# A change to a kernel

A Trainium2 kernel in Tile for eight cores. Each change is traced through the code before it is run; then its result is given, and at the end why.

## The inputs

From the reference program:

~~~python
kernel_name = 'mk_early_fusion_d1_tok_img768_r4_2cabc1'
~~~

The reference program's inputs, by name, type and shape, before any split over the cores:

~~~text
x: bfloat16 [8, 3, 96, 96]
txt: bfloat16 [8, 512, 192]
L0_tok_W: bfloat16 [192, 768]
L0_tok_b: bfloat16 [192]
L0_attn_Wq: bfloat16 [192, 192]
L0_attn_Wk: bfloat16 [192, 192]
L0_attn_Wv: bfloat16 [192, 192]
L0_attn_Wo: bfloat16 [192, 192]
L0_attn_gammas: bfloat16 [3]
L0_attn_gn_weight: bfloat16 [192]
L0_attn_gn_bias: bfloat16 [192]
L0_ffn_router_w: bfloat16 [16, 192]
L0_ffn_w1: bfloat16 [192, 3072]
L0_ffn_w2: bfloat16 [3072, 192]
~~~

## The kernel

This version passes the check below.

~~~python
import numpy as np
import ml_dtypes
from concourse import bass, mybir
from concourse.libnrt import get_dma_mask_from_physical, logical_to_physical_core_id, PhysicalAddress
BF = mybir.dt.bfloat16
F32 = mybir.dt.float32
AF = mybir.ActivationFunctionType
OP = mybir.AluOpType
AX = mybir.AxisListType
L = 548
NB = 5
D = 192
NW = 24
NP = 36
EPS = 1e-5
CA = 384
PS = bass.MemoryType.PSUM
def input_shard_spec():
    ax = ("core_a", "core_b", "hbm")
    return {"x": (ax, None, None, None), "txt": (ax, None, None)}
def _expert(w):
    return w if w < 8 else 8 + (w - 8) // 2
def kernel(tc, ins, outs):
    nc = tc.nc
    V, S, G, T, SP = nc.vector, nc.scalar, nc.gpsimd, nc.tensor, nc.sync
    out = outs[0]
    x = ins["x"]
    with (
        tc.tile_pool(name="const", bufs=1) as cp,
        tc.tile_pool(name="sb", bufs=3) as sb,
        tc.tile_pool(name="sbT", bufs=8) as sbT,
        tc.tile_pool(name="psS", bufs=3, space=PS) as psS,
        tc.tile_pool(name="psT", bufs=2, space=PS) as psT,
        tc.tile_pool(name="psO", bufs=1, space=PS) as psO,
        tc.tile_pool(name="psY", bufs=1, space=PS) as psY,
        tc.tile_pool(name="psX", bufs=1, space=PS) as psX,
    ):
        def bank(pool, dt=F32):
            return pool.tile([128, 512 if dt == F32 else 1024], dt, name="bank")
        ntmp = [0]
        def tmp(dt=F32):
            ntmp[0] += 1
            return bank((psO, psY)[ntmp[0] % 2], dt)
        def order(inst, prev):
            tc.add_manual_dep(inst.ins, prev.ins.name,
                              mybir.DependencyInfo(mybir.DependencyClass.NoSync, mybir.DependencyReason.DATA),
                              reason="order")
        pe_prev = [None]
        def pch(inst):
            if pe_prev[0] is not None:
                order(inst, pe_prev[0])
            pe_prev[0] = inst
            return inst
        ident = cp.tile([128, 128], BF, name="ident")
        h = cp.tile([128, NB, D], BF, name="h")
        hN = cp.tile([128, 4, D], BF, name="hN")
        wqk = cp.tile([128, 3, D], BF, name="wqk")
        wst = cp.tile([96, 2, 2, D], BF, name="wst")
        wtok = cp.tile([96, 2, 768], BF, name="wtok")
        patch = cp.tile([128, 768], BF, name="patch")
        patchT = cp.tile([128, 6, 128], BF, name="patchT")
        bb = cp.tile([NP, D], BF, name="bb")
        gam = cp.tile([128, 3], BF, name="gam")
        gnp = cp.tile([96, 2, 2], BF, name="gnp")
        rw = cp.tile([16, D], BF, name="rw")
        w1 = cp.tile([128, 2, 3072], BF, name="w1")
        w2 = cp.tile([128, NW, D], BF, name="w2")
        dist = cp.tile([128, L], F32, name="dist")
        dec = cp.tile([128, 3, L], F32, name="dec")
        sel = cp.tile([96, 2, 2, 96], BF, name="sel")
        vmask = cp.tile([128, 4, 128], BF, name="vmask")
        vone = cp.tile([128, 3 * 65], F32, name="vone")
        hd = lambda t: (96 * t + np.arange(96)) // 64
        sel_np = np.zeros((96, 2, 2, 96), np.float32)
        for t in range(2):
            for u in range(2):
                sel_np[:, t, u, :] = hd(t)[:, None] == hd(u)[None, :]
        vm_np = np.zeros((128, 4, 128), np.float32)
        for b in range(4):
            for i in range(5):
                if b < i:
                    vm_np[:, b, 36 + i] = 1.0
        vo_np = np.zeros((128, 3, 65), np.float32)
        vo_np[0:36, :, 64] = 1.0
        sel_d = nc.inline_tensor(sel_np.reshape(96, -1).astype(ml_dtypes.bfloat16), name="sel_c")
        vm_d = nc.inline_tensor(vm_np.reshape(128, -1).astype(ml_dtypes.bfloat16), name="vm_c")
        vo_d = nc.inline_tensor(vo_np.reshape(128, -1), name="vo_c")
        def wload(eng, k, name):
            eng.dma_start(out=wst[:, k, :, :], in_=ins[name][:, :].rearrange("(z p) d -> p z d", p=96))
        def xload(eng, i, c):
            eng.dma_start(out=patch[6 * i:6 * i + 6, 256 * c:256 * c + 256].rearrange("j (r q) -> j r q", r=16),
                          in_=x[0, c, 16 * i:16 * i + 16, :].rearrange("r (j q) -> j r q", q=16))
        S.preload_act_table_set("natural_log_exp_and_others")
        SP.dma_start(out=h[:, 0:4, :], in_=ins["txt"][0, :, :].rearrange("(p s) d -> p s d", s=4))
        SP.dma_start(out=wqk[:, 0, :], in_=ins["L0_attn_Wq"][0:128, :])
        SP.dma_start(out=wqk[:, 1, :], in_=ins["L0_attn_Wk"][0:128, :])
        SP.dma_start(out=wqk[0:64, 2, :], in_=ins["L0_attn_Wq"][128:192, :])
        SP.dma_start(out=wqk[64:128, 2, :], in_=ins["L0_attn_Wk"][128:192, :])
        wload(SP, 0, "L0_attn_Wv")
        S.dma_start(out=wtok[:], in_=ins["L0_tok_W"][:, :].rearrange("(z p) d -> p z d", p=96))
        G.memset(ident[:], 1.0)
        G.affine_select(out=ident[:], in_=ident[:], pattern=[[-1, 128]], compare_op=OP.is_equal,
                        fill=0.0, base=0, channel_multiplier=1)
        G.dma_start(out=gam[:], in_=ins["L0_attn_gammas"][:].partition_broadcast(128))
        G.iota(dist[:], pattern=[[1, L]], base=0, channel_multiplier=-1, allow_small_or_imprecise_dtypes=True)
        V.memset(patch[:], 0.0)
        V.memset(h[:, 4, :], 0.0)
        for n, (i, c) in enumerate([(i, c) for i in range(6) for c in range(3)]):
            xload(G if n % 5 in (1, 3) else SP, i, c)
        SP.dma_start(out=vmask[:].rearrange("p b c -> p (b c)"), in_=vm_d[:, :])
        SP.dma_start(out=bb[:], in_=ins["L0_tok_b"][:].partition_broadcast(NP))
        SP.dma_start(out=vone[:], in_=vo_d[:, :])
        wload(SP, 1, "L0_attn_Wo")
        SP.dma_start(out=hN[:, 0:2, :], in_=ins["txt"][0, 0:256, :].rearrange("(p s) d -> p s d", s=2))
        for t in range(2):
            SP.dma_start(out=hN[64 * t:64 * t + 64, 2:4, :],
                         in_=ins["txt"][0, 256:512, :].rearrange("(s q t) d -> t q s d", s=2, t=2)[t])
        SP.dma_start(out=rw[:], in_=ins["L0_ffn_router_w"][:, :])
        SP.dma_start(out=gnp[:, 0, :], in_=ins["L0_attn_gn_weight"][:].rearrange("(t p) -> p t", p=96))
        SP.dma_start(out=gnp[:, 1, :], in_=ins["L0_attn_gn_bias"][:].rearrange("(t p) -> p t", p=96))
        SP.dma_start(out=sel[:].rearrange("p a b c -> p (a b c)"), in_=sel_d[:, :])
        SP.dma_start(out=w1[:, 0, :], in_=ins["L0_ffn_w1"][0:128, :])
        SP.dma_start(out=w1[:, 1, :], in_=ins["L0_ffn_w1"][64:192, :])
        SP.dma_start(out=w2[:, 0:8, :], in_=ins["L0_ffn_w2"][0:1024, :].rearrange("(b p) d -> p b d", p=128))
        SP.dma_start(out=w2[:, 8:24, :].rearrange("p (b s) d -> p b s d", s=2),
                     in_=ins["L0_ffn_w2"][1024:3072, :].rearrange("(b p s) d -> p b s d", p=128, s=2))
        wT = cp.tile([96, 2, 576], BF, name="wT")
        woT = cp.tile([96, 2, D], BF, name="woT")
        rwT = cp.tile([128, 2, 16], BF, name="rwT")
        wtokT = cp.tile([128, 6, D], BF, name="wtokT")
        xn = cp.tile([128, NB, D], BF, name="xn")
        xnT = cp.tile([96, 2, 640], BF, name="xnT")
        qp = [cp.tile([128, 640], BF, name=f"qp{k}") for k in range(3)]
        kA = cp.tile([128, L], BF, name="kA")
        kB = cp.tile([128, L], BF, name="kB")
        va = cp.tile([128, NB, 3, 65], BF, name="va")
        wvp = cp.tile([96, 2, 3, 65], BF, name="wvp")
        lng = cp.tile([128, 3], F32, name="lng")
        epsb = cp.tile([128, 1], F32, name="epsb")
        onesm = cp.tile([128, 2], BF, name="onesm")
        oT = cp.tile([97, 2, 640], BF, name="oT")
        V.memset(epsb[:], EPS)
        V.memset(qp[0][64:128, :], 0.0)
        V.memset(qp[1][0:64, :], 0.0)
        V.memset(qp[2][0:64, :], 0.0)
        V.memset(qp[0][0:64, L:640], 0.0)
        V.memset(qp[1][64:128, L:640], 0.0)
        V.memset(qp[2][64:128, L:640], 0.0)
        V.memset(xnT[:, :, L:640], 0.0)
        G.memset(va[:, 0:4, :, 64:65], 1.0)
        G.memset(patchT[:], 0.0)
        G.memset(wvp[:, :, :, 64:65], 0.0)
        G.memset(rwT[0:64, 1, :], 0.0)
        G.memset(onesm[:], 1.0)
        G.memset(onesm[:, 1:2], 0.0)
        G.memset(onesm[0:NP, 1:2], 1.0)
        wd = [L - 128 * i for i in range(NB)]
        sd = [cp.tile([128, 3, wd[i] + 5], F32, name=f"sd{i}") for i in range(NB)]
        pw = [128 * (4 - i) + 128 for i in range(NB)]
        P = [cp.tile([128, 3, pw[i]], BF, name=f"P{i}") for i in range(NB)]
        for i in (3, 2, 1, 0, 4):
            G.memset(sd[i][:, :, wd[i]:wd[i] + 5], -1e30)
            if i:
                G.memset(sd[i][:, :, wd[i] + i:wd[i] + i + 1], 0.0)
            G.memset(P[i][:, :, wd[i] + 5:pw[i]], 0.0)
        st = cp.tile([128, NB, 6], F32, name="st")
        mv = cp.tile([128, NB, 2], F32, name="mv")
        rs = cp.tile([128, NB], F32, name="rs")
        def ln_stats(src, blocks, st, mv, rs):
            for b in blocks:
                V.bn_stats(out=st[:, b, :], in_=src(b))
                V.bn_aggr(out=mv[:, b, :], in_=st[:, b, :])
            b0, b1 = blocks[0], blocks[-1] + 1
            S.activation(out=rs[:, b0:b1], in_=mv[:, b0:b1, 1], func=AF.Ln, bias=epsb[:, 0:1])
            return S.activation(out=rs[:, b0:b1], in_=rs[:, b0:b1], func=AF.Exp, scale=-0.5)
        def ln_apply(eng, src, dst, b, mv, rs):
            return eng.tensor_scalar(out=dst[:, b, :], in0=src(b), scalar1=mv[:, b, 0:1], scalar2=rs[:, b:b + 1],
                              op0=OP.subtract, op1=OP.mult)
        hb = lambda b: h[:, b, :]
        rexp = ln_stats(hb, [0, 1, 2, 3], st, mv, rs)
        for t in range(2):
            pt = bank(psS, BF)
            for k in range(3):
                T.transpose(out=pt[0:96, 128 * k:128 * k + 128], in_=wqk[:, k, 96 * t:96 * t + 96], identity=ident[:])
            S.copy(out=wT[:, t, 0:384], in_=pt[0:96, 0:384])
        pt = tmp(BF)
        for t in range(2):
            for z in range(2):
                T.transpose(out=pt[0:96, 192 * t + 96 * z:192 * t + 96 * z + 96], in_=wst[:, 0, z, 96 * t:96 * t + 96],
                            identity=ident[0:96, 0:96])
        wvev = S.copy(out=wT[:, :, 384:576], in_=pt[0:96, 0:384].rearrange("d (t c) -> d t c", t=2))
        for b in range(4):
            lapply = ln_apply(V, hb, xn, b, mv, rs)
        for t in range(2):
            pt = bank(psT, BF)
            for b in range(4):
                xtr = T.transpose(out=pt[0:96, 128 * b:128 * b + 128], in_=xn[:, b, 96 * t:96 * t + 96], identity=ident[:])
            last_x = (V.tensor_copy if t else S.copy)(out=xnT[:, t, NP:L].rearrange("d (p s) -> d s p", s=4),
                                                      in_=pt[0:96, 0:512].rearrange("d (s p) -> d s p", s=4))
            if t == 0:
                xev = last_x
        for z in range(2):
            pt = tmp(BF)
            for k in range(3):
                for t in range(2):
                    order(T.transpose(out=pt[:, 192 * k + 96 * t:192 * k + 96 * t + 96],
                                      in_=wtok[:, t, 128 * (3 * z + k):128 * (3 * z + k) + 128],
                                      identity=ident[0:96, 0:96]), xtr)
            order(V.tensor_copy(out=wtokT[:, 3 * z:3 * z + 3, :], in_=pt[:, 0:576].rearrange("p (k d) -> p k d", k=3)), last_x)
        order(V.tensor_scalar(out=lng[:], in0=gam[:], scalar1=1e-18, scalar2=None, op0=OP.max), lapply)
        order(S.activation(out=lng[:], in_=lng[:], func=AF.Ln), wvev)
        for hh in range(3):
            order(S.activation(out=dec[:, hh, :], in_=dist[:], func=AF.Exp, scale=lng[:, hh:hh + 1]), xev)
        G.affine_select(out=dec[:, :, 0:128], in_=dec[:, :, 0:128], pattern=[[0, 3], [1, 128]], compare_op=OP.is_ge,
                        fill=0.0, base=0, channel_multiplier=-1)
        def qk(c0, c1):
            n = c1 - c0
            for g in range(3):
                pq = bank(psS) if n > 64 else tmp()
                for t in range(2):
                    T.matmul(out=pq[:, 0:n], lhsT=wT[:, t, 128 * g:128 * g + 128], rhs=xnT[:, t, c0:c1], start=t == 0, stop=t == 1)
                if g == 0:
                    V.tensor_scalar(out=qp[0][0:64, c0:c1], in0=pq[0:64, 0:n], scalar1=0.125, scalar2=None, op0=OP.mult)
                    V.tensor_scalar(out=qp[1][64:128, c0:c1], in0=pq[64:128, 0:n], scalar1=0.125, scalar2=None, op0=OP.mult)
                elif g == 1:
                    S.copy(out=kA[:, c0:c1], in_=pq[:, 0:n])
                else:
                    S.copy(out=kB[:, c0:c1], in_=pq[:, 0:n])
                    S.mul(out=qp[2][64:128, c0:c1], in_=pq[0:64, 0:n], mul=0.125)
        def vblk(b):
            pv = tmp()
            for t in range(2):
                T.matmul(out=pv[:, 0:D], lhsT=xnT[:, t, 128 * b:128 * b + 128], rhs=wT[:, t, 384:576], start=t == 0, stop=t == 1)
            (V.tensor_copy if b % 2 else S.copy)(out=va[:, b, :, 0:64], in_=pv[:, 0:D].rearrange("p (h e) -> p h e", h=3))
        qk(NP, L)
        for b in (3, 2, 1):
            vblk(b)
        for t in range(2):
            G.tensor_copy(out=wvp[:, t, :, 0:64], in_=wT[:, t, 384:576].rearrange("p (h e) -> p h e", h=3))
        G.memset(oT[96:97, 1, :], 1.0)
        px = bank(psX)
        pt = bank(psT, BF)
        for k in range(6):
            T.transpose(out=pt[:, 128 * k:128 * k + 128], in_=patch[:, 128 * k:128 * k + 128], identity=ident[:])
        V.tensor_copy(out=patchT[:, :, 0:NP], in_=pt[:, 0:768].rearrange("p (k c) -> p k c", k=6)[:, :, 0:NP])
        pe = tmp()
        for k in range(6):
            T.matmul(out=pe[:, 0:D], lhsT=patchT[:, k, :], rhs=wtokT[:, k, :], start=k == 0, stop=k == 5)
        V.tensor_tensor(out=h[0:NP, 4, :], in0=pe[0:NP, 0:D], in1=bb[:], op=OP.add)
        ln_stats(hb, [4], st, mv, rs)
        ln_apply(V, hb, xn, 4, mv, rs)
        pt = tmp(BF)
        for t in range(2):
            T.transpose(out=pt[0:96, 128 * t:128 * t + 128], in_=xn[:, 4, 96 * t:96 * t + 96], identity=ident[:])
        S.copy(out=xnT[:, :, 0:NP], in_=pt[0:96, 0:256].rearrange("d (t c) -> d t c", t=2)[:, :, 0:NP])
        vblk(0)
        pv = tmp()
        for b in range(4):
            T.matmul(out=pv[:, 0:195], lhsT=vmask[:, b, :], rhs=va[:, b, :, :].rearrange("p h e -> p (h e)"),
                     start=b == 0, stop=False)
        for t in range(2):
            T.matmul(out=pv[:, 0:195], lhsT=xnT[:, t, 512:640], rhs=wvp[:, t, :, :].rearrange("p h e -> p (h e)"),
                     start=False, stop=t == 1)
        V.tensor_tensor(out=va[:, 4, :, :].rearrange("p h e -> p (h e)"), in0=pv[:, 0:195], in1=vone[:], op=OP.add)
        qk(0, NP)
        pt = tmp(BF)
        for t in range(2):
            for z in range(2):
                T.transpose(out=pt[0:96, 192 * t + 96 * z:192 * t + 96 * z + 96],
                            in_=wst[:, 1, z, 96 * t:96 * t + 96], identity=ident[0:96, 0:96])
        S.copy(out=woT[:], in_=pt[0:96, 0:384].rearrange("d (t c) -> d t c", t=2))
        woP = cp.tile([96, 2, D], BF, name="woP")
        G.tensor_tensor(out=woP[:], in0=woT[:], in1=gnp[:, 0, :].unsqueeze(2).broadcast_to([96, 2, D]), op=OP.mult)
        pt = tmp(BF)
        for t in range(2):
            T.transpose(out=pt[:, 16 * t:16 * t + 16], in_=rw[:, 64 * t:64 * t + 128], identity=ident[0:16, 0:16])
        S.copy(out=rwT[:, 0, :], in_=pt[:, 0:16])
        S.copy(out=rwT[64:128, 1, :], in_=pt[64:128, 16:32])
        units = [(i, hh) for i in (3, 2, 1, 0, 4) for hh in range(3)]
        nms, pTs, pos = {}, {}, {}
        def stage_a(i, hh):
            w = wd[i]
            c0 = 128 * i
            if hh == 0:
                nms[i] = cp.tile([128, 4], F32, name=f"nm{i}")
            nm = nms[i]
            kk = kB if hh == 2 else kA
            parts = [(0, w)] if w <= 512 else [(0, 274), (274, w)]
            init = 0.0 if i else -3.0e38
            for z, (a0, a1) in enumerate(parts):
                sp_ = bank(psS)
                T.matmul(out=sp_[:, 0:a1 - a0], lhsT=qp[hh][:, c0:c0 + 128], rhs=kk[:, c0 + a0:c0 + a1], start=True, stop=True)
                k = hh if z == len(parts) - 1 else 3
                V.tensor_tensor_reduce(out=sd[i][:, hh, a0:a1], in0=sp_[:, 0:a1 - a0], in1=dec[:, hh, a0:a1], scale=1.0,
                                       scalar=init, op0=OP.mult, op1=OP.max, accum_out=nm[:, k:k + 1])
                init = nm[:, 3:4]
            V.tensor_scalar(out=nm[:, hh:hh + 1], in0=nm[:, hh:hh + 1], scalar1=-1.0, scalar2=None, op0=OP.mult)
            S.activation(out=P[i][:, hh, 0:w + 5], in_=sd[i][:, hh, :], func=AF.Exp, bias=nm[:, hh:hh + 1])
        def stage_b(i, hh):
            nj = NB - i
            pt = bank(psT, BF)
            for j in range(nj):
                T.transpose(out=pt[:, 128 * j:128 * j + 128], in_=P[i][:, hh, 128 * j:128 * j + 128], identity=ident[:])
            pT = sbT.tile([128, 640], BF, name="pT")
            (V.tensor_copy if hh == 1 else S.copy)(out=pT[:, 0:128 * nj], in_=pt[:, 0:128 * nj])
            pTs[i, hh] = pT
        def stage_c(i, hh):
            nj = NB - i
            if hh == 0:
                pos[i] = bank(psO)[:, 0:195].rearrange("p (h e) -> p h e", h=3)
            pov, pT = pos[i], pTs[i, hh]
            last = i == units[-1][0]
            ch = pch if last and hh == 2 else (lambda inst: inst)
            for j in range(nj):
                ch(T.matmul(out=pov[:, hh, :], lhsT=pT[:, 128 * j:128 * j + 128], rhs=va[:, i + j, hh, :], start=j == 0, stop=j == nj - 1))
            if hh < 2:
                return
            if last:
                warm(WARM[0])
            c0 = 128 * i
            rc = sb.tile([128, 3], F32, name="rc")
            V.reciprocal(out=rc[:], in_=pov[:, :, 64])
            ob = sb.tile([128, D], BF, name="ob")
            V.tensor_tensor(out=ob[:].rearrange("p (h e) -> p h e", h=3), in0=pov[:, :, 0:64],
                            in1=rc[:].unsqueeze(2).broadcast_to([128, 3, 64]), op=OP.mult)
            oq = sb.tile([128, D], BF, name="oq")
            (V if last else G).tensor_tensor(out=oq[:], in0=ob[:], in1=ob[:], op=OP.mult)
            mc = 1 if i == 4 else 0
            def sums(k, src):
                for t in range(2):
                    ch(T.matmul(out=px[0:96, 2 * t + k:2 * t + k + 1], lhsT=src[:, 96 * t:96 * t + 96], rhs=onesm[:, mc:mc + 1],
                                start=(i, k, t) == (units[0][0], 0, 0), stop=last, skip_group_check=True))
            def flip():
                ot = bank(psY, BF)[0:96, 0:256]
                for t in range(2):
                    ch(T.transpose(out=ot[:, 128 * t:128 * t + 128], in_=ob[:, 96 * t:96 * t + 96], identity=ident[:]))
                S.copy(out=oT[0:96, :, c0:c0 + 128], in_=ot.rearrange("d (t c) -> d t c", t=2))
            if last:
                sums(0, ob)
                sums(1, oq)
                flip()
            else:
                flip()
                sums(0, ob)
                sums(1, oq)
        WARM = (8, 4, 15, 24)
        wb = [None]
        def warm(n):
            if wb[0] is None:
                wb[0] = bank(psS)
            for _ in range(n):
                pch(T.matmul(out=wb[0][:, 0:128], lhsT=ident[:], rhs=ident[:], start=True, stop=True))
        LOOK = 6
        for u in units[:LOOK]:
            stage_a(*u)
        for n, u in enumerate(units):
            if n + LOOK < len(units):
                stage_a(*units[n + LOOK])
            stage_b(*u)
            if n:
                stage_c(*units[n - 1])
        stage_c(*units[-1])
        xn2 = cp.tile([128, NB, D], BF, name="xn2")
        xn2T = cp.tile([128, 2, 512], BF, name="xn2T")
        xn2P = cp.tile([128, 2, 128], BF, name="xn2P")
        h2p = cp.tile([NP, D], F32, name="h2p")
        gsum = cp.tile([96, 2, 2], BF, name="gsum")
        m2 = cp.tile([96, 2], F32, name="m2")
        ga = cp.tile([96, 2], F32, name="ga")
        gv = cp.tile([96, 2], F32, name="gv")
        gc = cp.tile([96, 2], BF, name="gc")
        woS = cp.tile([97, 2, D], BF, name="woS")
        st2 = cp.tile([128, NB, 6], F32, name="st2")
        mv2 = cp.tile([128, NB, 2], F32, name="mv2")
        rs2 = cp.tile([128, NB], F32, name="rs2")
        nmr = cp.tile([128, NB], F32, name="nmr")
        G.memset(xn2[:, 4, :], 0.0)
        G.memset(xn2P[:, :, NP:128], 0.0)
        acb = [bank(psT) for _ in range(2)]
        acc = [acb[b % 2][:, 256 * (b // 2):256 * (b // 2) + D] for b in range(4)]
        acc4 = px[:, 64:64 + D]
        for b in range(4):
            T.matmul(out=acc[b], lhsT=ident[:], rhs=hN[:, b, :], start=b < 2, stop=False, skip_group_check=True)
        RN = 1.0 / (64.0 * L)
        V.tensor_scalar(out=gsum[:].rearrange("p t k -> p (t k)"), in0=px[0:96, 0:4], scalar1=RN, scalar2=None, op0=OP.mult)
        pr = bank(psO)[:, 0:D]
        for t in range(2):
            pch(T.matmul(out=pr, lhsT=gnp[:, 1, t:t + 1].broadcast_to([96, 128]), rhs=woT[:, t, :], start=t == 0, stop=False,
                         skip_group_check=True))
        warm(WARM[1])
        pgv = px[0:96, 32:36].rearrange("p (u k) -> p u k", u=2)
        for u in range(2):
            for t in range(2):
                pch(T.matmul(out=pgv[:, u, :], lhsT=sel[:, t, u, :], rhs=gsum[:, t, :], start=t == 0, stop=t == 1))
        pch(T.matmul(out=acc4, lhsT=ident[:], rhs=h[:, 4, :], start=True, stop=False, skip_group_check=True))
        warm(WARM[2])
        S.activation(out=m2[:], in_=pgv[:, :, 0], func=AF.Square)
        for u in range(2):
            V.scalar_tensor_tensor(out=gv[:, u:u + 1], in0=pgv[:, u, 1:2], scalar=m2[:, u:u + 1], in1=m2[:, u:u + 1],
                                   op0=OP.max, op1=OP.subtract)
        S.activation(out=gv[:], in_=gv[:], func=AF.Ln, bias=epsb[0:96, 0:1])
        S.activation(out=gv[:], in_=gv[:], func=AF.Exp, scale=-0.5)
        igc = V.scalar_tensor_tensor(out=gc[:], in0=pgv[:, :, 0], scalar=-1.0, in1=gv[:], op0=OP.mult, op1=OP.mult)
        order(V.tensor_scalar(out=woS[0:96, 0, :], in0=woP[:, 0, :], scalar1=gv[:, 0:1], scalar2=None, op0=OP.mult), igc)
        S.mul(out=woS[0:96, 1, :], in_=woP[:, 1, :], mul=gv[:, 1:2])
        for t in range(2):
            pch(T.matmul(out=pr, lhsT=gc[:, t:t + 1].broadcast_to([96, 128]), rhs=woP[:, t, :], start=False, stop=t == 1,
                         skip_group_check=True))
        S.copy(out=woS[96:97, 1, :], in_=pr[96:97, :])
        for b0, t in ((0, 0), (0, 1), (2, 0), (2, 1)):
            for b in (b0, b0 + 1):
                ot = oT[0:96 + t, t, NP:L]
                if b < 2:
                    parts = [(acc[b], ot[:, 0:256].rearrange("d (p s) -> d s p", s=2)[:, b, :])]
                else:
                    ot = ot[:, 128 * b:128 * b + 128].rearrange("d (q u) -> d u q", u=2)
                    parts = [(acc[b][64 * u:64 * u + 64, :], ot[:, u, :]) for u in range(2)]
                for o, i in parts:
                    pch(T.matmul(out=o, lhsT=i, rhs=woS[0:96 + t, t, :], start=False, stop=t == 1, skip_group_check=True))
        for t in range(2):
            pch(T.matmul(out=acc4, lhsT=oT[0:96 + t, t, 0:128], rhs=woS[0:96 + t, t, :], start=False, stop=t == 1,
                         skip_group_check=True))
        warm(WARM[3])
        def rstd(b0, b1, n=128):
            S.activation(out=rs2[0:n, b0:b1], in_=mv2[0:n, b0:b1, 1], func=AF.Ln, bias=epsb[0:n, 0:1])
            return S.activation(out=rs2[0:n, b0:b1], in_=rs2[0:n, b0:b1], func=AF.Exp, scale=-0.5)
        rexp = []
        for p in range(2):
            for b in (2 * p, 2 * p + 1):
                order(V.bn_stats(out=st2[:, b, :], in_=acc[b]), igc)
            for b in (2 * p, 2 * p + 1):
                agg = V.bn_aggr(out=mv2[:, b, :], in_=st2[:, b, :])
            rexp.append(rstd(2 * p, 2 * p + 2))
        for p in range(2):
            b = 2 * p + 1
            i = V.scalar_tensor_tensor(out=nmr[:, b:b + 1], in0=mv2[:, b, 0:1], scalar=-1.0, in1=rs2[:, b:b + 1], op0=OP.mult, op1=OP.mult)
            order(i, agg)
            i = V.tensor_scalar(out=xn2[:, b - 1, :], in0=acc[b - 1], scalar1=mv2[:, b - 1, 0:1], scalar2=rs2[:, b - 1:b],
                                op0=OP.subtract, op1=OP.mult)
            if p == 0:
                order(V.bn_stats(out=st2[0:NP, 4, :], in_=acc4[0:NP, :]), i)
                V.bn_aggr(out=mv2[0:NP, 4, :], in_=st2[0:NP, 4, :])
            i = S.activation(out=xn2[:, b, :], in_=acc[b], func=AF.Identity, bias=nmr[:, b:b + 1], scale=rs2[:, b:b + 1])
            order(i, rexp[1])
        ex4 = rstd(4, 5, NP)
        for b in range(4):
            pt = bank(psS, BF)
            for t in range(2):
                pch(T.transpose(out=pt[:, 128 * t:128 * t + 128], in_=xn2[:, b, 64 * t:64 * t + 128], identity=ident[:]))
            xev = (S.copy if b == 2 else V.tensor_copy)(out=xn2T[:, :, 128 * b:128 * b + 128],
                                                       in_=pt[:, 0:256].rearrange("d (t c) -> d t c", t=2))
        cscrB = nc.dram_tensor("cscrB", [16, NP], BF)
        cscrA = nc.dram_tensor("cscrA", [8, 512], BF)
        combA = cp.tile([128, 16, 512], BF, name="combA")
        combB = cp.tile([128, 16, NP], BF, name="combB")
        def router(lhs, nb, early, lg, pc):
            lg = lg.rearrange("p (b e) -> p b e", b=nb)
            for k in range(nb):
                for t in range(2):
                    pch(T.matmul(out=lg[:, k, :], lhsT=lhs(t, k), rhs=rwT[:, t, :], start=t == 0, stop=t == 1,
                                 skip_group_check=True))
            yield
            m8 = cp.tile([128, nb, 8], F32, name=f"m8{nb}")
            th = cp.tile([128, nb, 16], F32, name=f"th{nb}")
            dn = cp.tile([128, nb, 16], F32, name=f"dn{nb}")
            mr = cp.tile([128, nb, 16], F32, name=f"mr{nb}")
            cb = cp.tile([128, 192], BF, name=f"cb{nb}")
            sm = cp.tile([128, nb], F32, name=f"sm{nb}")
            G.memset(cb[:], 0.0)
            for k in range(nb):
                V.max(out=m8[:, k, :], in_=lg[:, k, :])
            V.tensor_tensor(out=th[:], in0=lg, in1=m8[:, :, 0:1].broadcast_to([128, nb, 16]), op=OP.subtract)
            ex = S.activation(out=th[:], in_=th[:], func=AF.Tanh, scale=0.5)
            order(ex, gtab())
            for k in range(nb):
                V.match_replace(out=mr[:, k, :], in_to_replace=m8[:, k, :], in_values=lg[:, k, :], imm_value=-3.0e38)
            lt = V.tensor_tensor(out=mr[:], in0=mr[:], in1=lg, op=OP.is_lt)
            order(V.tensor_scalar(out=dn[:], in0=th[:], scalar1=-1.0, scalar2=1.0, op0=OP.mult, op1=OP.add), lt)
            V.reciprocal(out=dn[:], in_=dn[:])
            V.scalar_tensor_tensor(out=mr[:], in0=th[:], scalar=1.0, in1=mr[:], op0=OP.add, op1=OP.mult)
            th = dn
            for k in range(nb):
                V.tensor_tensor_reduce(out=mr[:, k, :], in0=mr[:, k, :], in1=th[:, k, :], scale=1.0, scalar=0.0,
                                       op0=OP.mult, op1=OP.add, accum_out=sm[:, k:k + 1])
            V.reciprocal(out=sm[:], in_=sm[:])
            icb = V.tensor_tensor(out=cb[:, 0:16 * nb].rearrange("p (b e) -> p b e", b=nb), in0=mr[:],
                            in1=sm[:].unsqueeze(2).broadcast_to([128, nb, 16]), op=OP.mult)
            yield ex
            if early:
                for k in range(nb):
                    pch(T.transpose(out=pc[:, 128 * k:128 * k + 128], in_=cb[:, 16 * k:16 * k + 128], identity=ident[:]))
                n = 128 * nb
            else:
                n = NP
                pch(T.matmul(out=pc, lhsT=cb[:, 0:128], rhs=ident[:, 0:n], start=True, stop=True, skip_group_check=True))
            cT = cp.tile([16, n], BF, name=f"cT{nb}")
            yield cT, V.tensor_copy(out=cT[:], in_=pc[0:16, 0:n])
        gt = []
        def gtab():
            if not gt:
                gt.append(S.preload_act_table_set("gelu_apprx_tanh_and_others"))
                order(gt[0], ex4)
            return gt[0]
        lgb = bank(psO)
        rA = router(lambda t, k: xn2T[:, t, 128 * k:128 * k + 128], 4, True,
                    lgb[:, 0:64], px[:, 256:512].bitcast(BF))
        next(rA)
        osb = cp.tile([128, NB, D], BF, name="osb")
        hT = [cp.tile([128, 512], BF, name=f"hT{w}") for w in range(NW)]
        hP = [cp.tile([128, 12, NP], BF, name=f"hP{k}") for k in range(2)]
        seq6 = [{'S': psS, 'Y': psY, 'X': psX, 'O': psO}[c] for c in 'SSSYOSSSYOSSSYOSSSYOSSSX']
        nph = [0]
        def w1c(w, t):
            if w < 8:
                return lambda r0, r1: w1[r0:r1, t, 128 * w:128 * w + 128]
            e, s = (w - 8) // 2, (w - 8) % 2
            return lambda r0, r1: w1[r0:r1, t, 1024 + 256 * e:1280 + 256 * e].rearrange("p (q s) -> p q s", s=2)[:, :, s]
        def wide(w, out, rhs, start):
            t = w % 2
            pch(T.matmul(out=out, lhsT=w1c(w, t)(0, 128), rhs=rhs[:, t, :], start=start, stop=False, skip_group_check=True))
        def half(w, out, rhs):
            t = 1 - w % 2
            r0 = 64 * t
            pch(T.matmul(out=out, lhsT=w1c(w, t)(r0, r0 + 64), rhs=rhs[r0:r0 + 64, t, :], start=False, stop=True,
                         skip_group_check=True))
        ORD = list(range(8, NW)) + list(range(8))
        def up(z0, z1, after=None, mid=None, at=0, defer=False):
            ws = ORD[z0:z1]
            ph = {}
            for z, w in enumerate(ws):
                ph[w] = bank(seq6[nph[0] % len(seq6)])
                nph[0] += 1
                wide(w, ph[w][:], xn2T, True)
                if mid is not None and z == at - 1:
                    mid()
            for w in ws:
                half(w, ph[w][:], xn2T)
            gs = [(w, ph[w]) for w in ws]
            if not defer:
                gelus(gs, after)
            return gs
        def gelus(gs, after=None):
            for w, p in gs:
                gi = S.activation(out=hT[w][:], in_=p[:], func=AF.Gelu_apprx_tanh)
                order(gi, glp[0] if glp else gtab())
                glp[:] = [gi]
                if after is not None:
                    order(gi, after)
        glp = []
        glast = {}
        def gate(g, after=None):
            for z, w in enumerate(ORD[4 * g:4 * g + 4]):
                eng = G if z == 3 and g < 5 else V
                i = eng.tensor_tensor(out=hT[w][:], in0=hT[w][:], in1=combA[:, _expert(w), :], op=OP.mult)
                if eng in glast:
                    order(i, glast[eng])
                glast[eng] = i
                if after is not None and eng is V:
                    order(i, after)
        def down(zs, blocks):
            for z in zs:
                w = ORD[z]
                for b in blocks:
                    pch(T.matmul(out=acc[b], lhsT=hT[w][:, 128 * b:128 * b + 128], rhs=w2[:, w, :],
                                 start=False, stop=z == NW - 1, skip_group_check=True))
        exA = next(rA)
        up(0, 2, exA)
        up(2, 4)
        up(4, 6)
        cc = []
        up(6, 8, mid=lambda: cc.append(next(rA)), at=1)
        cTA, _ = cc[0]
        lnp = V.tensor_scalar(out=xn2[0:NP, 4, :], in0=acc4[0:NP, :], scalar1=mv2[0:NP, 4, 0:1], scalar2=rs2[0:NP, 4:5],
                              op0=OP.subtract, op1=OP.mult)
        order(lnp, _)
        order(V.tensor_copy(out=h2p[:], in_=acc4[0:NP, :]), lnp)
        for k in range(8, 16):
            if k == 11:
                SP.dma_start(out=cscrA[:, :], in_=cTA[0:8, :])
            SP.dma_start(out=combA[:, k, :], in_=cTA[k:k + 1, :].unsqueeze(1).broadcast_to([1, 128, 512]))
        for k in (0, 4):
            SP.dma_start(out=combA[:, k:k + 4, :].rearrange("p e c -> p (e c)"),
                         in_=cscrA[k:k + 4, :].rearrange("r c -> (r c)").partition_broadcast(128))
        ptp = px[:, 384:384 + 2 * NP].rearrange("p (u c) -> p u c", u=2)
        def patch_t():
            for t in range(2):
                pch(T.matmul(out=ptp[:, t, :], lhsT=xn2[:, 4, 64 * t:64 * t + 128], rhs=ident[:, 0:NP], start=True, stop=True,
                             skip_group_check=True))
        up(8, 10)
        patch_t()
        V.tensor_copy(out=xn2P[:, :, 0:NP], in_=ptp)
        rP = router(lambda t, k: xn2P[:, t, :], 1, False, px[:, 256:272], px[:, 320:320 + NP])
        up(10, 12)
        next(rP)
        exP = next(rP)
        order(exP, glp[0])
        gate(0)
        up(12, 14, exP)
        gate(1)
        up(14, 16)
        down(range(0, 4), (0, 1))
        gate(2)
        down(range(4, 8), (0, 1))
        cT = [next(rP)[0]]
        SP.dma_start(out=cscrB[:, :], in_=cT[0][:])
        SP.dma_start(out=combB[:].rearrange("p e c -> p (e c)"), in_=cscrB[:, :].rearrange("e c -> (e c)").partition_broadcast(128))
        up(16, 20)
        gate(3)
        down(range(8, 12), (0, 1))
        up(20, 24)
        gate(4)
        gate(5)
        down(range(12, 20), (0, 1))
        php = [bank(psY), bank(psS)]
        for w in range(NW):
            wide(w, php[w % 2][:, NP * (w // 2):NP * (w // 2) + NP], xn2P[:, :, 0:NP], w < 2)
            if w == 11:
                down(range(20, NW), (0,))
                down(range(20, NW), (1,))
        for w in range(NW):
            half(w, php[w % 2][:, NP * (w // 2):NP * (w // 2) + NP], xn2P[:, :, 0:NP])
        V.tensor_copy(out=osb[:, 0, :], in_=acc[0])
        S.copy(out=osb[:, 1, :], in_=acc[1])
        for k in range(2):
            S.activation(out=hP[k][:].rearrange("p w c -> p (w c)"), in_=php[k][:, 0:12 * NP], func=AF.Gelu_apprx_tanh)
            V.tensor_tensor(out=hP[k][:, 0:4, :], in0=hP[k][:, 0:4, :],
                            in1=combB[:, 0:8, :].rearrange("p (e k) c -> p e k c", k=2)[:, :, k, :], op=OP.mult)
            V.tensor_tensor(out=hP[k][:, 4:12, :], in0=hP[k][:, 4:12, :], in1=combB[:, 8:16, :], op=OP.mult)
        down(range(NW), (2,))
        S.copy(out=osb[:, 2, :], in_=acc[2])
        down(range(NW), (3,))
        V.tensor_copy(out=osb[:, 3, :], in_=acc[3])
        pf = [bank(psX)[0:NP, 0:D], bank(psS)[64:64 + NP, 0:D]]
        seq = [z % 2 for z in range(20)] + [0] * 4
        for z, c in enumerate(seq):
            pch(T.matmul(out=pf[c], lhsT=hP[z % 2][:, z // 2, :], rhs=w2[:, z, :], start=z == c, stop=z == (NW - 1, 19)[c],
                         skip_group_check=True))
        V.tensor_tensor(out=h2p[:], in0=pf[1], in1=h2p[:], op=OP.add)
        V.tensor_tensor(out=osb[0:NP, 4, :], in0=pf[0], in1=h2p[:], op=OP.add)
        pieces = [(0, 2), (2, 3), (3, 4), (4, 5)]
        rows = [NP if b0 == 4 else 128 * (b1 - b0) for b0, b1 in pieces]
        ev = [cp.tile([128, 8, 2 * D], BF, name="ev0"), cp.tile([64, 8, 2 * D], BF, name="ev2"),
              cp.tile([64, 8, 2 * D], BF, name="ev3"), nc.dram_tensor("ev4", [8, NP, D], BF)]
        every = [e[:] for e in ev[0:3]] + [ev[3][:, :, :]]
        with tc.collective(replica_groups=[list(range(8))], shared_outs=every, sems=len(pieces)) as cc:
            for arm in tc.SwitchCoreId([mybir.EngineType.Pool, mybir.EngineType.SP], n=128):
                rank = arm.logical % 8
                phys = [logical_to_physical_core_id(arm.logical - rank + r, arm.node_id_4) for r in range(8)]
                if rank:
                    pa = PhysicalAddress.from_phys(phys[0], node_id=arm.node_id_4)
                    mask = get_dma_mask_from_physical(phys[rank], phys[0])
                    for k, (b0, b1) in enumerate(pieces):
                        n = NP if b0 == 4 else 128
                        src = osb[0:n, b0:b1, :].rearrange("p b d -> p (b d)")
                        dst = ev[k][rank, :, :] if k == 3 else ev[k][:, rank, :]
                        halves = [(dst[:, D * t:D * t + D], src[64 * t:64 * t + 64, :]) for t in range(2)] if k in (1, 2) else [(dst, src)]
                        for d, i in halves:
                            cc.remote_dma(d, i, remote_sem=cc.sems[k], pid=pa.pnc, routing_id=pa.rid, dma_engine_mask=mask)
                else:
                    cc.wait_entry_barrier(synchronizes=every)
                    tot = sum(bin(get_dma_mask_from_physical(phys[r], phys[0])).count("1") for r in range(1, 8))
                    for k, (b0, b1) in enumerate(pieces):
                        n = NP if b0 == 4 else 128
                        t0 = 0 if b0 == 4 else NP + 128 * b0
                        t1 = t0 + rows[k]
                        q = 4 if b0 == 4 else 16
                        if k in (1, 2):
                            SP.dma_start(out=out[0, t0:t1, :].rearrange("(q t) d -> t q d", t=2), in_=osb[0:n, b0, :])
                        else:
                            SP.dma_start(out=out[0, t0:t1, :].rearrange("(p b) d -> p b d", p=n), in_=osb[0:n, b0:b1, :])
                        cc.wait_inc(cc.sems[k], tot * (2 if k in (1, 2) else 1), acquire=[every[k]])
                        if k < 3:
                            SP.dma_start(out=out[1:8, t0:t1, :].rearrange("r (p s) d -> p r (s d)", s=2), in_=ev[k][:, 1:8, :])
                        else:
                            SP.dma_start(out=out[1:8, t0:t1, :].rearrange("r (q t) d -> r q (t d)", q=q),
                                         in_=ev[k][1:8, :, :].rearrange("r (q t) d -> r q (t d)", q=q))
~~~

## The check

Each version is built for the chip and then run in the instruction-level simulator with its race detector on. The run must end, and the outputs must be finite and agree with the reference within bounds. A version can fail by a data race, a semaphore race, a deadlock, NaN or inf, wrong values, a read of memory that it has not written, or a refusal by the build. The simulator fills memory that was never written with NaN and refuses most reads of bytes that still belong to an earlier tile. Tile gives a tile its slot at its first write; tiles of one tag take their slots in the order in which the code first writes them, while other ready work may be reordered; a deadlock over slots is found when the kernel is built.

## Change 1, to the kernel above

~~~diff
--- before.py
+++ after.py
@@ -398,8 +398,7 @@
         for u in range(2):
             V.scalar_tensor_tensor(out=gv[:, u:u + 1], in0=pgv[:, u, 1:2], scalar=m2[:, u:u + 1], in1=m2[:, u:u + 1],
                                    op0=OP.max, op1=OP.subtract)
-        S.activation(out=gv[:], in_=gv[:], func=AF.Ln, bias=epsb[0:96, 0:1])
-        S.activation(out=gv[:], in_=gv[:], func=AF.Exp, scale=-0.5)
+        G.tensor_scalar(out=gv[:], in0=gv[:], scalar1=EPS, scalar2=-0.5, op0=OP.add, op1=OP.pow)
         igc = V.scalar_tensor_tensor(out=gc[:], in0=pgv[:, :, 0], scalar=-1.0, in1=gv[:], op0=OP.mult, op1=OP.mult)
         order(V.tensor_scalar(out=woS[0:96, 0, :], in0=woP[:, 0, :], scalar1=gv[:, 0:1], scalar2=None, op0=OP.mult), igc)
         S.mul(out=woS[0:96, 1, :], in_=woP[:, 1, :], mul=gv[:, 1:2])
@@ -422,8 +421,7 @@
                          skip_group_check=True))
         warm(WARM[3])
         def rstd(b0, b1, n=128):
-            S.activation(out=rs2[0:n, b0:b1], in_=mv2[0:n, b0:b1, 1], func=AF.Ln, bias=epsb[0:n, 0:1])
-            return S.activation(out=rs2[0:n, b0:b1], in_=rs2[0:n, b0:b1], func=AF.Exp, scale=-0.5)
+            return G.tensor_scalar(out=rs2[0:n, b0:b1], in0=mv2[0:n, b0:b1, 1], scalar1=EPS, scalar2=-0.5, op0=OP.add, op1=OP.pow)
         rexp = []
         for p in range(2):
             for b in (2 * p, 2 * p + 1):
~~~

### Trace

1. The diff, hunk by hunk.
 - Hunk 1: two ScalarE activations (Ln with `bias=epsb[0:96, 0:1]`, then Exp with `scale=-0.5`) on `gv` [96,2] F32 become one `G.tensor_scalar` in place, add EPS then pow -0.5.
 - Hunk 2: `rstd` loses the same pair on `rs2`; it becomes one GpSimd instruction from `mv2[0:n, b0:b1, 1]` to `rs2[0:n, b0:b1]`. Its return value feeds `rexp` and `ex4`.
 - No pool, tag, PSUM bank, DMA or collective semaphore line changes.

2. Memory legality. `gv`, `mv2` and `rs2` all come from `cp`, an SBUF pool. The Trainium skill's PSUM page bars GpSimd from PSUM; neither instruction has a PSUM operand, since `pgv` and `acc` were already reduced by VectorE into `gv` and `mv2`. Shapes: `gv` is [96,2] on both sides; the first call is `mv2[0:128, 0:2, 1]` → [128,2] into `rs2[0:128, 0:2]`; the second takes columns 2:4; the last is [36,1] into `rs2[0:36, 4:5]`. They match. The scalars are immediates, so the lost `epsb` read leaves no missing operand. The Trainium skill does not say which ALU ops GpSimd's tensor_scalar accepts; this is a residual build risk, with no printed line against it.

3. Values. The old pair gave exp(-0.5·ln(v+1e-5)) = (v+1e-5)^-0.5; the new op order is add first, pow second, which is the same function. Can the base be negative? `gv` is `max(pgv1, m2) - m2`, at least 0, so the base is at least 1e-5 and the result at most about 316. `mv2[..., 1]` is a variance from `bn_aggr`, also nonnegative. For block 4 only partitions 0..35 get statistics, and `rstd(4, 5, NP)` reads exactly those. No NaN arises here.

4. Ordering of `gv`. Writers: VectorE at u=0 and u=1, then GpSimd in place. Readers: `igc` and the `woS` half 0 on VectorE, `S.mul` for half 1 on ScalarE. These are tracked tile accesses, so the edges V→G, G→V and G→S receive semaphores. GpSimd reads partitions 0..95 written by VectorE, not by an earlier Pool instruction, so the skew between Q7 cores that the skill warns of has no producer here.

5. Ordering of `rs2`. p=0 writes columns 0:2, p=1 columns 2:4, then column 4. `nmr` for b=1 and b=3 reads columns 1 and 3 on VectorE; `xn2` for b=0 and b=2 reads 0 and 2; ScalarE's Identity reads `rs2` 1 and 3 as its scale; `lnp` reads column 4. Each has a tracked RAW edge to GpSimd.

6. Does the manual edge spoil one of them? `order(i, rexp[1])` is NoSync and now runs from ScalarE to GpSimd, whereas formerly both ends were ScalarE. For b=1 the real producer is `rexp[0]`, a separate edge. For b=3 the real producer is `rexp[1]` itself. Suppose the NoSync entry gave no wait there: the Identity also reads `nmr[:, 3:4]`, which VectorE writes after reading `rs2[:, 3:4]`, so ScalarE's wait on VectorE follows VectorE's wait on GpSimd. The order holds by either path.

7. `order(gt[0], ex4)` also crosses engines now. Could the Gelu table be loaded before the last use of the Ln/Exp set? The preload is placed after `ex4` in the schedule, and `ex4` depends on block 4's statistics, which depend on `woS`, `oT` and all attention output. The softmax Exps and first-layer Exp/Ln are therefore already in ScalarE's queue ahead of the load; the skill gives that queue as FIFO. With the second-norm Ln/Exp removed, only Identity and copies may land after it, and the skill says identity and copy sit in every set. Square precedes `igc`.

8. Cycle search. New edges run forwards from statistics to GpSimd to users. `G.memset(cb[:], 0.0)` in the router waits for nothing late; the first G gate comes after `combA`, downstream of `rs2`. `pch` keeps PE order, and no slot's first write moves in code. No cycle forms.

9. Weighing. The riskiest new access is ScalarE's Identity for b=3 reading `rs2[:, 3:4]` beside a cross-engine NoSync edge; the `nmr` read closes it. What remains is the builder's acceptance of pow on GpSimd and of such edges, against which no printed line speaks. The forecast is a pass.

Verdict before the run: it passes the check (chance of passing: 77 in 100).

### Result

The version was refused by the build.

~~~text
AssertionError: tensor_scalar on nc.gpsimd: op0=add and op1=pow must each be one of bypass, add, subtract, mult, max, min, is_equal, is_gt, is_ge, is_le, is_lt, the Pool engine's TENSOR_SCALAR op set (neuron-cc: NCC_IXCG966 "Instruction engine check failed (Pool)"; a bit-vector op pair is a Vector-engine-only form there, NCC_IBIR766). not_equal and the bit-vector ops run on nc.vector.tensor_scalar; divide, pow, mod and abs_max on neither engine's tensor_scalar
~~~

## Trying a fix

The message refuses `tensor_scalar` on `nc.gpsimd` because `op0=add` and `op1=pow` must each belong to the Pool set, and `pow` does not. Moving the call to `nc.vector` is no cure, since the message bars `pow` from both engines' `tensor_scalar`. The change brings the pair in twice: on `gv`, reached first when the kernel is traced, and inside `rstd`, called three times for `rs2`. Step 2 left the set open as a risk. A repair can supply (v + EPS)^-0.5 from listed operations, off ScalarE. Only `add` and `mult` are needed: a first guess from the float's bit pattern, 1597463007 - 0.5 * bits, then Newton steps y * (1.5 - 0.5 * x * y * y). Undoing to Ln and Exp would give up the aim.

~~~diff
--- before.py
+++ after.py
@@ -399,5 +399,19 @@
             V.scalar_tensor_tensor(out=gv[:, u:u + 1], in0=pgv[:, u, 1:2], scalar=m2[:, u:u + 1], in1=m2[:, u:u + 1],
                                    op0=OP.max, op1=OP.subtract)
-        G.tensor_scalar(out=gv[:], in0=gv[:], scalar1=EPS, scalar2=-0.5, op0=OP.add, op1=OP.pow)
+        I32 = mybir.dt.int32
+        def rsq(var, out, n, c, tag):
+            xe = cp.tile([n, c], F32, name=f"xe{tag}")
+            yg = cp.tile([n, c], F32, name=f"yg{tag}")
+            yt = cp.tile([n, c], F32, name=f"yt{tag}")
+            G.tensor_scalar(out=xe[:], in0=var, scalar1=EPS, scalar2=None, op0=OP.add)
+            G.tensor_scalar(out=yg[:].bitcast(I32), in0=xe[:].bitcast(I32), scalar1=-0.5, scalar2=1597463007.0,
+                            op0=OP.mult, op1=OP.add)
+            for it in range(3):
+                G.tensor_tensor(out=yt[:], in0=yg[:], in1=yg[:], op=OP.mult)
+                G.tensor_tensor(out=yt[:], in0=yt[:], in1=xe[:], op=OP.mult)
+                G.tensor_scalar(out=yt[:], in0=yt[:], scalar1=-0.5, scalar2=1.5, op0=OP.mult, op1=OP.add)
+                inst = G.tensor_tensor(out=out if it == 2 else yg[:], in0=yg[:], in1=yt[:], op=OP.mult)
+            return inst
+        rsq(gv[:], gv[:], 96, 2, "g")
         igc = V.scalar_tensor_tensor(out=gc[:], in0=pgv[:, :, 0], scalar=-1.0, in1=gv[:], op0=OP.mult, op1=OP.mult)
         order(V.tensor_scalar(out=woS[0:96, 0, :], in0=woP[:, 0, :], scalar1=gv[:, 0:1], scalar2=None, op0=OP.mult), igc)
@@ -422,5 +436,5 @@
         warm(WARM[3])
         def rstd(b0, b1, n=128):
-            return G.tensor_scalar(out=rs2[0:n, b0:b1], in0=mv2[0:n, b0:b1, 1], scalar1=EPS, scalar2=-0.5, op0=OP.add, op1=OP.pow)
+            return rsq(mv2[0:n, b0:b1, 1], rs2[0:n, b0:b1], n, b1 - b0, b0)
         rexp = []
         for p in range(2):
~~~

Both `pow` calls are gone and only `add` and `mult` remain. The base is at least 1e-5, so its bits stay positive; the guess is within about 4 percent and three Newton steps bring it near fp32 accuracy. Rounding of the int32 arithmetic in fp32 moves the guess only slightly. The new tiles are tiny and have their own names. The main risks are the build's acceptance of int32 views with float immediates on GpSimd, and of cross-engine `order` edges. Chance of passing: 76 in 100.

The patched version passed the check.

The run confirms that both `rsq` uses build with `add` and `mult` on GpSimd, int32 views included, and that the outputs agree within bounds; the patched version was not run on a chip. The patch cures the fault and keeps the Ln and Exp pairs off ScalarE. It gives up the change's single instruction: each call now issues 14, and its root is approximated. No other printed line uses `pow`.

## Why change 1 failed

The rule that decides the case comes from the message: each op of a Pool `tensor_scalar` must be in that engine's set, whatever the memory, shapes and values of its operands. Before the change the root was taken by ScalarE's activations `AF.Ln` and `AF.Exp`, to which this rule does not apply, and no `tensor_scalar` of the kernel asked for a power.

On a chip. The build refuses this version, so no program exists and nothing reaches a chip.

The trace in hindsight. Step 2 is where the forecast failed. It asked about the ALU ops and ended: "this is a residual build risk, with no printed line against it." It settled legality for memory and shape only and took the absence of a rule for acceptance; step 9 repeated it.

The printed kernel gave a warning. Every inverse square root in it is an Ln followed by an Exp on ScalarE, and no instruction uses `OP.pow`. Its GpSimd arithmetic is `mult` through `tensor_tensor`; `G.tensor_scalar` never occurs in it. An op and an engine form both new to the kernel deserved more weight than a 77 allows. The exact op set is not printed before the run.

Step 7 leaves out later ScalarE work: besides Identity and copies there are the router's Tanh, ordered by `order(ex, gtab())`, and the Gelus, both meant to follow the new table.

The build stopped before the change's order could be tested. The patched version keeps its moves from ScalarE to GpSimd, and the edges from `rexp[1]` and `ex4` built and ran there without a race or deadlock. That agrees with steps 4 to 6 and 8, though for a longer chain of Pool instructions.

To carry over. When a change moves arithmetic to GpSimd's `tensor_scalar`, check each of `op0` and `op1` against that engine's op set; `pow` is refused there and, by the message, on VectorE's `tensor_scalar` as well.
